# A change to a kernel

A Trainium2 kernel in Tile. Each change is traced through the code before it is run; then its result is given, and at the end why.

## The inputs

From the reference program:

~~~python
kernel_name = 'mk_seq_preln_d1_jaxref_r4_1d669d'
~~~

The reference program's inputs, by name, type and shape:

~~~text
L0_attn_x: float32 [8, 1024, 256]
L0_attn_ln_g: float32 [256]
L0_attn_ln_b: float32 [256]
L0_attn_W_in: float32 [256, 1024]
L0_attn_conv_w: float32 [512, 1, 4]
L0_attn_conv_b: float32 [512]
L0_attn_W_xproj: float32 [512, 96]
L0_attn_W_dt: float32 [64, 512]
L0_attn_b_dt: float32 [512]
L0_attn_A_log: float32 [512, 16]
L0_attn_D_param: float32 [512]
L0_attn_W_out: float32 [512, 256]
L0_ffn_Wg: float32 [256, 8]
L0_ffn_bg: float32 [8]
L0_ffn_W1: float32 [8, 256, 512]
L0_ffn_b1: float32 [8, 512]
L0_ffn_W2: float32 [8, 512, 256]
L0_ffn_b2: float32 [8, 256]
L0_ffn_gamma: float32 [256]
L0_ffn_beta: float32 [256]
~~~

## The kernel

This version passes the check below.

~~~python
from contextlib import ExitStack
import concourse.bass as bass
import concourse.tile as tile
from concourse import mybir
from concourse._compat import with_exitstack
F32 = mybir.dt.float32
F32R = mybir.dt.float32r
BF16 = mybir.dt.bfloat16
I32 = mybir.dt.int32
U32 = mybir.dt.uint32
AF = mybir.ActivationFunctionType
ALU = mybir.AluOpType
AX = mybir.AxisListType
PSUM = bass.MemoryType.PSUM
DRAM = bass.MemoryType.DRAM
B, L, DM = 8, 1024, 256
NTOK = B * L
DI = 512
NS = 16
DTR = 64
NE = 8
FF = 512
TC = 256
NCH = L // TC
NTT = NTOK // 128
EPS = 1e-5
MT = 256
NMT = (2 * NTOK + NE * (MT - 1)) // MT
RW = 260
WROW = 2308
NROW = NMT * MT
@with_exitstack
def tile_mamba_moe(
    ctx: ExitStack,
    tc: tile.TileContext,
    x, ln_g, ln_b, W_in, conv_w, conv_b, W_xproj, W_dt, b_dt, A_log, D_param, W_out,
    Wg, bg, b2, gamma, beta, wpack,
    c_ident, c_mask, c_su, c_dest, c_k33, c_desc, c_pcol, c_eidx,
    out,
):
    nc = tc.nc
    ve, se, ge, pe = nc.vector, nc.scalar, nc.gpsimd, nc.tensor
    dram = ctx.enter_context(tc.tile_pool(name="dram", bufs=1, space=DRAM))
    x1_d = dram.tile([NTOK, DM], F32, name="x1_d")
    xb_d = dram.tile([NTOK, DM], F32, name="xb_d")
    c_d = dram.tile([NS, NTOK], F32, name="c_d")
    xs_d = dram.tile([NROW, RW], F32, name="xs_d")
    o_d = dram.tile([2 * NTOK, DM], F32, name="o_d")
    keep = ctx.enter_context(tc.tile_pool(name="keep", bufs=1))
    ident = keep.tile([128, 128], F32, name="ident")
    nc.sync.dma_start(ident, c_ident)
    su = keep.tile([128, 128], F32, name="su")
    nc.sync.dma_start(su, c_su)
    ones = keep.tile([128, 128], F32, name="ones")
    ge.memset(ones, 1.0)
    mhalf = keep.tile([128, 16], F32, name="mhalf")
    ge.memset(mhalf, -0.5)
    rc = keep.tile([128, NE], F32, name="rc")
    ve.memset(rc, 0.0)
    desc = keep.tile([128, NE], F32, name="desc")
    nc.sync.dma_start(desc, c_desc)
    dest = keep.tile([128, 2, NTT], I32, name="dest")
    nc.sync.dma_start(dest, c_dest)
    eidx = keep.tile([128, NE], F32, name="eidx")
    nc.sync.dma_start(eidx, c_eidx)
    pcol = keep.tile([128, 1], F32, name="pcol")
    nc.sync.dma_start(pcol, c_pcol)
    k33 = keep.tile([128, 33], F32, name="k33")
    nc.sync.dma_start(k33, c_k33)
    alloc = keep.tile([128, NE], F32, name="alloc")
    ve.memset(alloc, 0.0)
    p0 = keep.tile([128, NE], F32, name="p0")
    ve.memset(p0, 0.0)
    tot = keep.tile([128, 1], F32, name="tot")
    ve.memset(tot, 0.0)
    pex = keep.tile([128, 1], F32, name="pex")
    ve.memset(pex, 0.0)
    def rstd(dst, var, tmp, n):
        ve.tensor_scalar(tmp, var, EPS, None, ALU.add)
        ge.tensor_tensor(dst, tmp, mhalf[:, :n], ALU.pow)
    with ExitStack() as p1:
        cst = p1.enter_context(tc.tile_pool(name="cst", bufs=1))
        wdp = p1.enter_context(tc.tile_pool(name="wdp", bufs=3, space=DRAM))
        psb = p1.enter_context(tc.tile_pool(name="psb", bufs=2, space=PSUM))
        psy = p1.enter_context(tc.tile_pool(name="psy", bufs=1, space=PSUM))
        psm = p1.enter_context(tc.tile_pool(name="psm", bufs=2, space=PSUM))
        identb = cst.tile([128, 128], BF16, name="identb")
        ve.tensor_copy(identb, ident)
        mask = cst.tile([128, 16, 4], BF16, name="mask")
        wih = cst.tile([128, 2, 2 * DI], F32R, name="wih")
        wil = cst.tile([128, 2, 2 * DI], F32R, name="wil")
        wdh = cst.tile([128, DI], F32R, name="wdh")
        wdl = cst.tile([128, DI], F32R, name="wdl")
        with tc.tile_pool(name="ld", bufs=1) as ld:
            mf = ld.tile([128, 16], F32, name="mf")
            nc.sync.dma_start(mf, c_mask)
            ve.tensor_copy(mask, mf.unsqueeze(2).broadcast_to([128, 16, 4]))
            wi = ld.tile([128, 2, 2 * DI], F32, name="wi")
            nc.sync.dma_start(wi, W_in.rearrange("(k p) f -> p k f", p=128))
            ve.tensor_copy(wih, wi)
            ve.tensor_tensor(wil, wi, wih.bitcast(F32), ALU.subtract)
            wd = ld.tile([128, DI], F32, name="wd")
            nc.sync.dma_start(wd[0:64], W_dt)
            nc.sync.dma_start(wd[64:128], W_dt)
            ve.tensor_copy(wdh, wd)
            ve.tensor_tensor(wdl, wd, wdh.bitcast(F32), ALU.subtract)
        sb1 = p1.enter_context(tc.tile_pool(name="sb1", bufs=1))
        sb2 = p1.enter_context(tc.tile_pool(name="sb2", bufs=2))
        sb3 = p1.enter_context(tc.tile_pool(name="sb3", bufs=3))
        wx = cst.tile([128, 4, 96], F32, name="wx")
        nc.sync.dma_start(wx, W_xproj.rearrange("(k p) f -> p k f", p=128))
        wo = cst.tile([128, 4, DM], F32, name="wo")
        nc.sync.dma_start(wo, W_out.rearrange("(k p) f -> p k f", p=128))
        wg = cst.tile([128, 2, NE], F32, name="wg")
        nc.sync.dma_start(wg, Wg.rearrange("(k p) f -> p k f", p=128))
        bgs = cst.tile([128, NE], F32, name="bgs")
        nc.sync.dma_start(bgs, bg.partition_broadcast(128))
        cw = cst.tile([128, 4, 4], F32, name="cw")
        nc.sync.dma_start(cw, conv_w.rearrange("(k p) o f -> p k (o f)", p=128))
        cb = cst.tile([128, 4], F32, name="cb")
        nc.sync.dma_start(cb, conv_b.rearrange("(k p) -> p k", p=128))
        bdt = cst.tile([128, 4], F32, name="bdt")
        nc.sync.dma_start(bdt, b_dt.rearrange("(k p) -> p k", p=128))
        dp = cst.tile([128, 4], F32, name="dp")
        nc.sync.dma_start(dp, D_param.rearrange("(k p) -> p k", p=128))
        lg = cst.tile([128, 2], F32, name="lg")
        nc.sync.dma_start(lg, ln_g.rearrange("(k p) -> p k", p=128))
        lb = cst.tile([128, 2], F32, name="lb")
        nc.sync.dma_start(lb, ln_b.rearrange("(k p) -> p k", p=128))
        Aneg = cst.tile([128, 4, NS], F32, name="Aneg")
        nc.sync.dma_start(Aneg, A_log.rearrange("(k p) f -> p k f", p=128))
        se.activation(Aneg, Aneg, AF.Exp)
        ve.tensor_scalar(Aneg, Aneg, -1.0, None, ALU.mult)
        st = cst.tile([128, 4, NS], F32, name="st")
        xin = cst.tile([128, 4, TC + 3], F32, name="xin")
        patt = cst.tile([128, RW], F32, name="patt")
        ve.memset(patt, 0.0)
        ve.memset(patt[:, 256:257].bitcast(I32), 2 * NTOK)
        nc.sync.dma_start(
            xs_d.rearrange("(r p) c -> p r c", p=128),
            patt.unsqueeze(1).broadcast_to([128, NROW // 128, RW]),
        )
        F = {}
        LG = {}
        def front(c):
            b, q = divmod(c, NCH)
            T0 = c * TC
            xt = sb2.tile([128, 2, DM], F32, name="xt")
            nc.sync.dma_start(xt, x[b, q * TC : (q + 1) * TC, :].rearrange("(i p) d -> p i d", p=128))
            yield
            bn = sb2.tile([128, 2, 6], F32, name="bn")
            mv = sb2.tile([128, 2, 2], F32, name="mv")
            for i in range(2):
                ve.bn_stats(bn[:, i, :], xt[:, i, :])
            for i in range(2):
                ve.bn_aggr(mv[:, i, :], bn[:, i, :])
            sc = sb2.tile([128, 6, 2], F32, name="sc")
            rstd(sc[:, 0, :], mv[:, :, 1], sc[:, 1, :], 2)
            yield
            ve.tensor_tensor(sc[:, 1, :], sc[:, 0, :], sc[:, 0, :], ALU.mult)
            ve.tensor_tensor(sc[:, 1, :], sc[:, 1, :], mv[:, :, 1], ALU.mult)
            ve.tensor_scalar(sc[:, 4, :], sc[:, 0, :], 1.0, None, ALU.add)
            ve.tensor_tensor(sc[:, 5, :], sc[:, 0, :], mv[:, :, 0], ALU.mult)
            rstd(sc[:, 2, :], sc[:, 1, :], sc[:, 3, :], 2)
            xs = sb3.tile([128, 2, DM], F32, name="xs")
            for i in range(2):
                ve.tensor_scalar(xs[:, i, :], xt[:, i, :], sc[:, 4, i : i + 1], sc[:, 5, i : i + 1], ALU.mult, ALU.subtract)
            yield
            ve.tensor_tensor(sc[:, 2, :], sc[:, 2, :], sc[:, 0, :], ALU.mult)
            for i in range(2):
                ve.tensor_scalar(xt[:, i, :], xt[:, i, :], mv[:, i, 0:1], sc[:, 2, i : i + 1], ALU.subtract, ALU.mult)
            yield
            tp = psm.tile([128, 2, TC], F32, name="pm")
            for i in range(2):
                for k in range(2):
                    pe.transpose(tp[:, k, i * 128 : (i + 1) * 128], xt[:, i, k * 128 : (k + 1) * 128], ident)
            yield
            hT = sb1.tile([128, 2, TC], F32, name="hT")
            for k in range(2):
                se.activation(hT[:, k, :], tp[:, k, :], AF.Identity, scale=lg[:, k : k + 1], bias=lb[:, k : k + 1])
            hh = sb1.tile([128, 2, TC], F32R, name="hh")
            hl = sb1.tile([128, 2, TC], F32R, name="hl")
            yield
            ve.tensor_copy(hh, hT)
            ve.tensor_tensor(hl, hT, hh.bitcast(F32), ALU.subtract)
            if q == 0:
                ve.memset(xin[:, :, 0:3], 0.0)
            else:
                ve.tensor_copy(xin[:, :, 0:3], xin[:, :, TC : TC + 3])
            yield
            usz = sb3.tile([128, 8, TC], F32, name="usz")
            u = usz[:, 0:4, :]
            pend = []
            for pr in range(4):
                pm = psm.tile([128, 2, TC], F32, name="pm")
                for j in range(2):
                    ch = (pr * 2 + j) * 128
                    n = 0
                    for k in range(2):
                        for w_, h_ in ((wil, hh), (wih, hl), (wih, hh)):
                            pe.matmul(pm[:, j, :], w_[:, k, ch : ch + 128], h_[:, k, :], start=(n == 0), stop=(n == 5))
                            n += 1
                yield
                if pr < 2:
                    se.copy(xin[:, 2 * pr : 2 * pr + 2, 3:], pm)
                else:
                    se.copy(usz[:, 2 * pr : 2 * pr + 2, :], pm)
                if pr >= 1:
                    for d in (2 * pr - 2, 2 * pr - 1) if pr < 3 else ():
                        ve.tensor_scalar(u[:, d, :], xin[:, d, 0:TC], cw[:, d, 0:1], cb[:, d : d + 1], ALU.mult, ALU.add)
                        for t in range(1, 4):
                            ve.scalar_tensor_tensor(u[:, d, :], xin[:, d, t : t + TC], cw[:, d, t : t + 1], u[:, d, :], ALU.mult, ALU.add)
            yield
            se.activation(usz, usz, AF.Silu)
            se.preload_act_table_set("natural_log_exp_and_others")
            yield
            px = psm.tile([128, 2 * TC], F32, name="pm")
            for k in range(4):
                pe.matmul(px[0:96, 0:TC], wx[:, k, :], u[:, k, :], start=(k == 0), stop=(k == 3))
            yield
            dts = sb1.tile([128, TC], F32R, name="dts")
            se.copy(dts[0:64], px[0:64, 0:TC])
            bc = sb1.tile([128, TC], F32, name="bc")
            se.copy(bc[64:96], px[64:96, 0:TC])
            nc.sync.dma_start(c_d[:, T0 : T0 + TC], bc[80:96])
            ve.tensor_tensor(dts[64:128], px[0:64, 0:TC], dts[0:64].bitcast(F32), ALU.subtract)
            yield
            delta = sb2.tile([128, 4, TC], F32, name="delta")
            w = sb1.tile([128, 4, TC], F32, name="w")
            for pr in range(2):
                pm = psm.tile([128, 2, TC], F32, name="pm")
                for j in range(2):
                    d = pr * 2 + j
                    pe.matmul(pm[:, j, :], wdl[:, d * 128 : (d + 1) * 128], dts, start=True, stop=False)
                    pe.matmul(pm[:, j, :], wdh[:, d * 128 : (d + 1) * 128], dts, start=False, stop=True)
                yield
                for j in range(2):
                    d = pr * 2 + j
                    se.activation(delta[:, d, :], pm[:, j, :], AF.Identity, bias=bdt[:, d : d + 1])
            yield
            ve.tensor_scalar(w, delta, 40.0, None, ALU.min)
            bhl = sb1.tile([128, 16, 8, 16], BF16, name="bhl")
            bq = bc[64:80].rearrange("p (k t) -> p k t", t=16)
            br = sb1.tile([128, 16, 16], F32, name="br")
            b3 = [16, 16, 3, 16]
            ve.tensor_copy(bhl[64:80, :, 0:7:3, :], bq.unsqueeze(2).broadcast_to(b3))
            ve.tensor_tensor(br[64:80], bq, bhl[64:80, :, 0, :], ALU.subtract)
            ve.tensor_copy(bhl[64:80, :, 1:8:3, :], br[64:80].unsqueeze(2).broadcast_to(b3))
            b2_ = [16, 16, 2, 16]
            ve.tensor_tensor(
                bhl[64:80, :, 2:6:3, :], br[64:80].unsqueeze(2).broadcast_to(b2_), bhl[64:80, :, 1:2, :].broadcast_to(b2_), ALU.subtract
            )
            yield
            se.activation(w, w, AF.Exp)
            se.activation(w, w, AF.Ln, bias=1.0)
            pb = psm.tile([128, 16, NS], F32, name="pm")
            for tb in range(16):
                pe.matmul(pb[:, tb, :], bhl[64:80, tb].rearrange("p c t -> p (c t)"), identb[64:80, 64:80], start=True, stop=True)
            b4 = sb2.tile([128, 16, NS], BF16, name="b4")
            yield
            ve.tensor_tensor(delta, delta, w, ALU.max)
            ge.tensor_tensor(w, delta, u, ALU.mult)
            se.copy(b4, pb)
            yield
            wt = sb1.tile([128, 3, 2, DI], BF16, name="wt")
            wr = sb1.tile([128, DI], F32, name="wr")
            w_d = wdp.tile([3, TC, DI], BF16, name="w_d")
            for i in range(2):
                pm = psm.tile([128, DI], F32, name="pm")
                for d in range(4):
                    pe.transpose(pm[:, d * 128 : (d + 1) * 128], w[:, d, i * 128 : (i + 1) * 128], ident)
                yield
                se.copy(wt[:, 0, i, :], pm)
                ve.tensor_tensor(wr, pm, wt[:, 0, i, :], ALU.subtract)
                yield
                se.copy(wt[:, 1, i, :], wr)
                ve.tensor_tensor(wt[:, 2, i, :], wr, wt[:, 1, i, :], ALU.subtract)
                for p in range(3):
                    nc.sync.dma_start(w_d[p, i * 128 : (i + 1) * 128, :], wt[:, p, i, :])
            yield
            w4 = sb2.tile([128, 16, DI], BF16, name="w4")
            for cc in range(8):
                nc.sync.dma_start(w4[16 * cc : 16 * cc + 16], w_d[cc // 3].rearrange("(k t) d -> t k d", t=16))
            F[c] = dict(u=u, sz=usz[:, 4:8, :], delta=delta, w4=w4, b4=b4, xs=xs)
            yield
        P = {}
        def pc(i):
            c, r = divmod(i, 16)
            return c, r // 4, r % 4
        def stA(i):
            c, nq, d = pc(i)
            a = sb3.tile([128, 4, TC], F32, name="a")
            for k in range(4):
                n = nq * 4 + k
                se.activation(a[:, k, :], F[c]["delta"][:, d, :], AF.Exp, scale=Aneg[:, d, n : n + 1])
            P[i] = dict(a=a)
        def stR(i):
            c, nq, d = pc(i)
            T0 = c * TC
            n0 = nq * 4
            cbc = sb2.tile([128, 4, TC], F32, name="cbc")
            nc.sync.dma_start(cbc, c_d[n0 : n0 + 4, T0 : T0 + TC].partition_broadcast(128))
            R = sb2.tile([128, 16, 16, 4], BF16, name="R")
            RS = [128, 16, 16, 4]
            ve.tensor_tensor(
                R, F[c]["b4"][:, :, n0 : n0 + 4].unsqueeze(2).broadcast_to(RS), mask.unsqueeze(1).broadcast_to(RS), ALU.mult
            )
            F[c]["R", nq] = R
            F[c]["C", nq] = cbc
        def stB(i):
            c, nq, d = pc(i)
            R = F[c]["R", nq]
            w4 = F[c]["w4"]
            pb = psb.tile([128, TC * 4], F32, name="pb")
            for tb in range(16):
                pe.matmul(
                    pb[:, tb * 64 : (tb + 1) * 64],
                    w4[:, tb, d * 128 : (d + 1) * 128],
                    R[:, tb].rearrange("p t n -> p (t n)"),
                    start=True, stop=True,
                )
            P[i]["pb"] = pb
        def stS(i):
            c, nq, d = pc(i)
            q = c % NCH
            n0 = nq * 4
            f = P[i]
            s = sb3.tile([128, 4, TC], F32, name="s")
            for k in range(4):
                init = 0.0 if q == 0 else st[:, d, n0 + k : n0 + k + 1]
                ve.tensor_tensor_scan(s[:, k, :], f["a"][:, k, :], f["pb"][:, k : TC * 4 : 4], init, ALU.mult, ALU.add)
            if q < NCH - 1:
                ve.tensor_copy(st[:, d, n0 : n0 + 4], s[:, :, TC - 1])
            p = sb3.tile([128, 4, TC], F32, name="p")
            ge.tensor_tensor(p, s, F[c]["C", nq], ALU.mult)
            f["p"] = p
        def stY(i):
            c, nq, d = pc(i)
            f = F[c]
            if nq == 0 and d == 0:
                f["ys"] = [psy.tile([128, 2, TC], F32, name=f"py{h}") for h in range(2)]
            p = P.pop(i)["p"]
            for k in range(4):
                pe.matmul(
                    f["ys"][d // 2][:, d % 2, :], ident, p[:, k, :],
                    start=(nq == 0 and k == 0 and d % 2 == 0), stop=(nq == 3 and k == 3 and d % 2 == 1),
                )
        def post(c):
            b, q = divmod(c, NCH)
            T0 = c * TC
            f = F.pop(c)
            g = sb1.tile([128, 4, TC], F32, name="g")
            for d in range(4):
                ve.scalar_tensor_tensor(g[:, d, :], f["u"][:, d, :], dp[:, d : d + 1], f["ys"][d // 2][:, d % 2, :], ALU.mult, ALU.add)
            ve.tensor_tensor(g, g, f["sz"], ALU.mult)
            yield
            po = psm.tile([128, 2, DM], F32, name="pm")
            for i in range(2):
                for d in range(4):
                    pe.matmul(po[:, i, :], g[:, d, i * 128 : (i + 1) * 128], wo[:, d, :], start=(d == 0), stop=(d == 3))
            yield
            yield
            x1 = sb2.tile([128, 2, DM], F32, name="x1")
            ve.tensor_tensor(x1, po, f["xs"], ALU.add)
            nc.sync.dma_start(x1_d[T0 : T0 + TC, :].rearrange("(i p) d -> p i d", p=128), x1)
            bn = sb2.tile([128, 2, 6], F32, name="bn2")
            mv = sb2.tile([128, 2, 2], F32, name="mv2")
            for i in range(2):
                ve.bn_stats(bn[:, i, :], x1[:, i, :])
            for i in range(2):
                ve.bn_aggr(mv[:, i, :], bn[:, i, :])
            sc = sb2.tile([128, 2, 2], F32, name="sc2")
            rstd(sc[:, 0, :], mv[:, :, 1], sc[:, 1, :], 2)
            yield
            xb = sb2.tile([128, 2, DM], F32, name="xb")
            for i in range(2):
                ve.tensor_scalar(xb[:, i, :], x1[:, i, :], mv[:, i, 0:1], sc[:, 0, i : i + 1], ALU.subtract, ALU.mult)
            nc.sync.dma_start(xb_d[T0 : T0 + TC, :].rearrange("(i p) d -> p i d", p=128), xb)
            yield
            tp = psm.tile([128, 2, TC], F32, name="pm")
            for i in range(2):
                for k in range(2):
                    pe.transpose(tp[:, k, i * 128 : (i + 1) * 128], xb[:, i, k * 128 : (k + 1) * 128], ident)
            yield
            xbT = sb1.tile([128, 2, TC], F32, name="xbT")
            se.copy(xbT, tp)
            yield
            pl = psm.tile([128, 2, NE], F32, name="pm")
            for i in range(2):
                for k in range(2):
                    pe.matmul(pl[:, i, :], xbT[:, k, i * 128 : (i + 1) * 128], wg[:, k, :], start=(k == 0), stop=(k == 1))
            yield
            yield
            if q == 0:
                LG[b] = sb2.tile([128, 8, NE], F32, name="lgt")
            ve.tensor_tensor(LG[b][:, 2 * q : 2 * q + 2, :], pl, bgs.unsqueeze(1).broadcast_to([128, 2, NE]), ALU.add)
            yield
            if q == NCH - 1:
                yield from route(b)
        def route(b):
            lgt = LG.pop(b)
            S8 = [128, 8, NE]
            O = sb1.tile([128, 2, 8, NE], F32, name="O")
            lw = sb1.tile(S8, F32, name="lw")
            t8 = sb1.tile(S8, F32, name="t8")
            mx = sb1.tile([128, 4, 8], F32, name="mx")
            db = desc.unsqueeze(1).broadcast_to(S8)
            cur = lgt
            for k in range(2):
                ve.tensor_reduce(mx[:, k, :], cur, AX.X, ALU.max)
                ve.tensor_tensor(t8, cur, mx[:, k, :].unsqueeze(2).broadcast_to(S8), ALU.is_equal)
                ve.tensor_tensor(t8, t8, db, ALU.mult)
                ve.tensor_reduce(mx[:, 2, :], t8, AX.X, ALU.max)
                ve.tensor_tensor(O[:, k], t8, mx[:, 2, :].unsqueeze(2).broadcast_to(S8), ALU.is_equal)
                if k == 0:
                    ve.tensor_scalar(t8, O[:, 0], -1.0, 1.0, ALU.mult, ALU.add)
                    ve.tensor_tensor(lw, lgt, t8, ALU.mult)
                    ve.scalar_tensor_tensor(lw, O[:, 0], -3.0e38, lw, ALU.mult, ALU.add)
                    cur = lw
            gt = sb1.tile([128, 3, 8], F32, name="gt")
            ve.tensor_tensor(gt[:, 2, :], mx[:, 1, :], mx[:, 0, :], ALU.subtract)
            se.activation(gt[:, 2, :], gt[:, 2, :], AF.Exp)
            ve.tensor_scalar(gt[:, 1, :], gt[:, 2, :], 1.0, None, ALU.add)
            ve.reciprocal(gt[:, 0, :], gt[:, 1, :])
            ve.tensor_tensor(gt[:, 1, :], gt[:, 0, :], gt[:, 2, :], ALU.mult)
            yield
            ve.tensor_tensor(t8, O[:, 0], O[:, 1], ALU.add)
            pp = psm.tile([128, 2, 8, NE], F32, name="pm")
            t8f = t8.rearrange("p i e -> p (i e)")
            pe.matmul(pp[:, 0].rearrange("p i e -> p (i e)"), su, t8f, start=True, stop=True)
            pe.matmul(pp[:, 1].rearrange("p i e -> p (i e)"), ones, t8f, start=True, stop=True)
            cs = sb1.tile([128, NE, 8], F32, name="cs")
            for e in range(NE):
                ve.tensor_tensor_scan(cs[:, e, :], ones[:, 0:8], pp[:, 1, :, e], rc[:, e : e + 1], ALU.mult, ALU.add)
            csv = cs.rearrange("p e i -> p i e")
            ve.tensor_tensor(lw, csv, pp[:, 1], ALU.subtract)
            ve.tensor_tensor(lw, lw, pp[:, 0], ALU.add)
            ve.tensor_copy(rc, cs[:, :, 7])
            yield
            pk = sb1.tile([128, NE, 33], F32, name="pk")
            v = sb1.tile([128, 8, NE], F32, name="v")
            S33 = [128, NE, 33]
            ve.tensor_tensor(pk, rc.unsqueeze(2).broadcast_to(S33), k33.unsqueeze(1).broadcast_to(S33), ALU.is_gt)
            ve.tensor_reduce(v[:, 0, :], pk, AX.X, ALU.add)
            ve.tensor_tensor(v[:, 1, :], v[:, 0, :], alloc, ALU.subtract)
            ve.tensor_tensor_scan(v[:, 2, :], ones[:, 0:NE], v[:, 1, :], tot, ALU.mult, ALU.add)
            ve.tensor_tensor(v[:, 3, :], v[:, 2, :], v[:, 1, :], ALU.subtract)
            ve.tensor_tensor(v[:, 4, :], v[:, 3, :], alloc, ALU.subtract)
            ve.tensor_scalar(v[:, 4, :], v[:, 4, :], float(MT), None, ALU.mult)
            ve.tensor_scalar(v[:, 5, :], alloc, float(MT), None, ALU.mult)
            ve.tensor_tensor(v[:, 6, :], v[:, 4, :], p0, ALU.subtract)
            O2 = sb1.tile(S8, F32, name="O2")
            ve.tensor_tensor(O2, lw, v[:, 5, :].unsqueeze(1).broadcast_to(S8), ALU.is_ge)
            ve.tensor_tensor(O2, O2, v[:, 6, :].unsqueeze(1).broadcast_to(S8), ALU.mult)
            ve.tensor_tensor(O2, O2, p0.unsqueeze(1).broadcast_to(S8), ALU.add)
            ve.tensor_tensor(lw, lw, O2, ALU.add)
            ve.tensor_scalar(v[:, 7, :], v[:, 1, :], 0.0, None, ALU.is_gt)
            ve.tensor_tensor(v[:, 7, :], v[:, 7, :], v[:, 6, :], ALU.mult)
            ve.tensor_tensor(p0, p0, v[:, 7, :], ALU.add)
            ve.tensor_copy(alloc, v[:, 0, :])
            ve.tensor_copy(tot, v[:, 2, NE - 1 : NE])
            ve.tensor_scalar(v[:, 5, :], v[:, 3, :], pcol, None, ALU.is_le)
            ve.tensor_scalar(v[:, 6, :], v[:, 2, :], pcol, None, ALU.is_gt)
            ve.tensor_tensor(v[:, 5, :], v[:, 5, :], v[:, 6, :], ALU.mult)
            ve.tensor_tensor(v[:, 5, :], v[:, 5, :], eidx, ALU.mult)
            ve.tensor_reduce(v[:, 6, 0:1], v[:, 5, :], AX.X, ALU.add)
            ve.tensor_tensor(pex, pex, v[:, 6, 0:1], ALU.add)
            pos = sb1.tile([128, 2, 8], F32, name="pos")
            for k in range(2):
                ve.tensor_tensor(t8, O[:, k], lw, ALU.mult)
                ve.tensor_reduce(pos[:, k, :], t8, AX.X, ALU.add)
            posi = sb2.tile([128, 2, 8], I32, name="posi")
            ve.tensor_copy(posi, pos)
            yield
            for i in range(8):
                row = sb2.tile([128, 2, RW], F32, name="row")
                r0 = b * L + i * 128
                for k in range(2):
                    nc.sync.dma_start(row[:, k, 0:DM], xb_d[r0 : r0 + 128, :])
                ve.memset(row[:, :, 258:260], 0.0)
                ve.tensor_copy(row[:, :, 256:257].bitcast(I32), dest[:, :, b * 8 + i : b * 8 + i + 1])
                ve.tensor_copy(row[:, :, 257:258], gt[:, 0:2, i : i + 1])
                for k in range(2):
                    ge.indirect_dma_start(
                        xs_d, bass.IndirectOffsetOnAxis(ap=posi[:, k, i : i + 1].bitcast(U32), axis=0),
                        row[:, k, :], None,
                    )
                if i % 2:
                    yield
        NC_ = B * NCH
        NP = NC_ * 16
        active = []
        def pump():
            for g_ in list(active):
                if next(g_, "end") == "end":
                    active.remove(g_)
        with tc.manual_schedule():
            for g_ in (front(0),):
                for _ in g_:
                    pass
            LEAD = 30
            for i in range(-2 - LEAD + 16, NP + 3):
                if (i + LEAD) % 16 == 0 and 1 <= (i + LEAD) // 16 < NC_:
                    active.append(front((i + LEAD) // 16))
                if 0 <= i + 2 < NP:
                    stA(i + 2)
                if 0 <= i + 1 < NP:
                    if (i + 1) % 4 == 0:
                        stR(i + 1)
                    stB(i + 1)
                if 0 <= i < NP:
                    stS(i)
                if 0 <= i - 2 < NP:
                    stY(i - 2)
                    if (i - 2) % 16 == 15:
                        active.append(post((i - 2) // 16))
                pump()
            while active:
                pump()
    with ExitStack() as p2:
        m1 = p2.enter_context(tc.tile_pool(name="m1", bufs=1))
        m2 = p2.enter_context(tc.tile_pool(name="m2", bufs=2))
        m3 = p2.enter_context(tc.tile_pool(name="m3", bufs=3))
        q1 = p2.enter_context(tc.tile_pool(name="q1", bufs=2, space=PSUM))
        gam = m1.tile([128, DM], F32, name="gam")
        nc.sync.dma_start(gam, gamma.partition_broadcast(128))
        bet = m1.tile([128, DM], F32, name="bet")
        nc.sync.dma_start(bet, beta.partition_broadcast(128))
        dg = m1.tile([128, 128], F32, name="dg")
        ve.tensor_scalar(dg, ident, pex, None, ALU.mult)
        pw = q1.tile([128, 128], F32, name="pt")
        pe.matmul(pw, ones, dg, start=True, stop=True)
        wf = m1.tile([128, 128], F32, name="wf")
        ve.tensor_scalar(wf, pw, 128.0, pcol, ALU.mult, ALU.add)
        widx = m1.tile([128, 128], I32, name="widx")
        ve.tensor_copy(widx, wf)
        for j in range(NMT):
            wpk = m2.tile([128, WROW], F32, name="wpk")
            ge.indirect_dma_start(wpk, None, wpack, bass.IndirectOffsetOnAxis(ap=widx[:, j : j + 1].bitcast(U32), axis=0))
            xs2 = m3.tile([128, 2, RW], F32, name="xs2")
            nc.sync.dma_start(xs2, xs_d[j * MT : (j + 1) * MT, :].rearrange("(h p) c -> p h c", p=128))
            whi = m2.tile([128, 2048], F32R, name="whi")
            wlo = m2.tile([128, 2048], F32R, name="wlo")
            se.copy(whi, wpk[:, 0:2048])
            ve.tensor_tensor(wlo, wpk[:, 0:2048], whi.bitcast(F32), ALU.subtract)
            pt = q1.tile([128, 2, MT], F32, name="pt")
            for h in range(2):
                for k in range(2):
                    pe.transpose(pt[:, k, h * 128 : (h + 1) * 128], xs2[:, h, k * 128 : (k + 1) * 128], ident)
            xh = m2.tile([128, 2, MT], F32R, name="xh")
            xl = m2.tile([128, 2, MT], F32R, name="xl")
            se.copy(xh, pt)
            ve.tensor_tensor(xl, pt, xh.bitcast(F32), ALU.subtract)
            hf = m2.tile([128, 4, MT], F32, name="hf")
            for f2 in range(2):
                ph = q1.tile([128, 2, MT], F32, name="ph")
                for jj in range(2):
                    fo = (f2 * 2 + jj) * 128
                    n = 0
                    for k in range(2):
                        for w_, x_ in ((wlo, xh), (whi, xl), (whi, xh)):
                            pe.matmul(ph[:, jj, :], w_[:, k * 512 + fo : k * 512 + fo + 128], x_[:, k, :], start=(n == 0), stop=(n == 5))
                            n += 1
                    se.activation(hf[:, f2 * 2 + jj, :], ph[:, jj, :], AF.Relu, bias=wpk[:, 2048 + f2 * 2 + jj : 2049 + f2 * 2 + jj])
            hhi = m2.tile([128, 4, MT], F32R, name="hhi")
            hlo = m2.tile([128, 4, MT], F32R, name="hlo")
            ve.tensor_copy(hhi, hf)
            ve.tensor_tensor(hlo, hf, hhi.bitcast(F32), ALU.subtract)
            po = q1.tile([128, 2, DM], F32, name="po")
            ob = m3.tile([128, 2, DM], F32, name="ob")
            for h in range(2):
                n = 0
                for k in range(4):
                    for h_, w_ in ((hlo, whi), (hhi, wlo), (hhi, whi)):
                        pe.matmul(po[:, h, :], h_[:, k, h * 128 : (h + 1) * 128], w_[:, 1024 + k * 256 : 1280 + k * 256], start=(n == 0), stop=(n == 11))
                        n += 1
                ve.tensor_tensor(ob[:, h, :], po[:, h, :], wpk[:, 2052:2308], ALU.add)
                ge.tensor_scalar(ob[:, h, :], ob[:, h, :], xs2[:, h, 257:258], None, ALU.mult)
                ge.indirect_dma_start(
                    o_d, bass.IndirectOffsetOnAxis(ap=xs2[:, h, 256:257].bitcast(U32), axis=0),
                    ob[:, h, :], None, bounds_check=2 * NTOK - 1, oob_is_err=False,
                )
        for i in range(NTT // 2):
            r = slice(i * 256, i * 256 + 256)
            r2 = slice(NTOK + i * 256, NTOK + i * 256 + 256)
            ld = [m2.tile([128, 2, DM], F32, name=f"ld{k}") for k in range(4)]
            for t, s_ in zip(ld, (o_d[r, :], o_d[r2, :], xb_d[r, :], x1_d[r, :])):
                nc.sync.dma_start(t, s_.rearrange("(i p) d -> p i d", p=128))
            y = m2.tile([128, 2, DM], F32, name="y")
            ve.tensor_tensor(y, ld[0], ld[1], ALU.add)
            ve.tensor_tensor(y, y, ld[2], ALU.add)
            bn = m2.tile([128, 2, 6], F32, name="bn3")
            mv = m2.tile([128, 2, 2], F32, name="mv3")
            for h in range(2):
                ve.bn_stats(bn[:, h, :], y[:, h, :])
                ve.bn_aggr(mv[:, h, :], bn[:, h, :])
            sc = m2.tile([128, 2, 2], F32, name="sc3")
            rstd(sc[:, 0, :], mv[:, :, 1], sc[:, 1, :], 2)
            for h in range(2):
                ve.tensor_scalar(y[:, h, :], y[:, h, :], mv[:, h, 0:1], sc[:, 0, h : h + 1], ALU.subtract, ALU.mult)
            S2 = [128, 2, DM]
            ge.tensor_tensor(y, y, gam.unsqueeze(1).broadcast_to(S2), ALU.mult)
            ge.tensor_tensor(ld[3], ld[3], bet.unsqueeze(1).broadcast_to(S2), ALU.add)
            ve.tensor_tensor(y, y, ld[3], ALU.add)
            nc.sync.dma_start(out.rearrange("b l d -> (b l) d")[r, :].rearrange("(i p) d -> p i d", p=128), y)
_NAMES = {
    "x": "L0_attn_x", "ln_g": "L0_attn_ln_g", "ln_b": "L0_attn_ln_b", "W_in": "L0_attn_W_in",
    "conv_w": "L0_attn_conv_w", "conv_b": "L0_attn_conv_b", "W_xproj": "L0_attn_W_xproj",
    "W_dt": "L0_attn_W_dt", "b_dt": "L0_attn_b_dt", "A_log": "L0_attn_A_log",
    "D_param": "L0_attn_D_param", "W_out": "L0_attn_W_out", "Wg": "L0_ffn_Wg", "bg": "L0_ffn_bg",
    "b2": "L0_ffn_b2", "gamma": "L0_ffn_gamma", "beta": "L0_ffn_beta",
}
def kernel(**inputs):
    import numpy as np
    import concourse.bacc as bacc
    from concourse.bass_utils import run_bass_kernel_spmd
    arrs = {k: np.ascontiguousarray(inputs[v]) for k, v in _NAMES.items()}
    W1 = np.asarray(inputs["L0_ffn_W1"]).reshape(NE, 2, 128, FF).transpose(0, 2, 1, 3).reshape(NE, 128, 1024)
    W2 = np.asarray(inputs["L0_ffn_W2"]).reshape(NE, 4, 128, DM).transpose(0, 2, 1, 3).reshape(NE, 128, 1024)
    b1 = np.asarray(inputs["L0_ffn_b1"]).reshape(NE, 4, 128).transpose(0, 2, 1)
    b2r = np.broadcast_to(np.asarray(inputs["L0_ffn_b2"])[:, None, :], (NE, 128, DM))
    arrs["wpack"] = np.ascontiguousarray(np.concatenate([W1, W2, b1, b2r], axis=2).reshape(NE * 128, WROW))
    f = np.float32
    p = np.arange(128)
    arrs["c_ident"] = np.eye(128, dtype=f)
    arrs["c_mask"] = (p[:, None] % 16 == np.arange(16)[None, :]).astype(f)
    arrs["c_su"] = (p[:, None] < p[None, :]).astype(f)
    tok = np.arange(NTT)[None, :] * 128 + p[:, None]
    arrs["c_dest"] = np.stack([tok, tok + NTOK], axis=1).astype(np.int32)
    arrs["c_k33"] = np.broadcast_to(np.arange(33, dtype=f) * MT, (128, 33)).copy()
    arrs["c_desc"] = np.broadcast_to(NE - np.arange(NE, dtype=f), (128, NE)).copy()
    arrs["c_pcol"] = p[:, None].astype(f)
    arrs["c_eidx"] = np.broadcast_to(np.arange(NE, dtype=f), (128, NE)).copy()
    nc = bacc.Bacc("TRN2", target_bir_lowering=False, num_devices=1)
    feed, args = {}, {}
    for k, a in arrs.items():
        feed["in_" + k] = a
        args[k] = nc.dram_tensor("in_" + k, a.shape, mybir.dt.from_np(a.dtype), kind="ExternalInput").ap()
    args["out"] = nc.dram_tensor("out_0_dram", (B, L, DM), F32, kind="ExternalOutput").ap()
    with tile.TileContext(nc) as tc:
        tile_mamba_moe(tc, **args)
    r = run_bass_kernel_spmd(nc, [feed], core_ids=[0])
    return r.results[0]["out_0_dram"]
~~~

## The check

Each version is built for the chip and then run in the instruction-level simulator with its race detector on. The run must end, and the outputs must be finite and agree with the reference within bounds. A version can fail by a data race, a semaphore race, a deadlock, NaN or inf, wrong values, a read of memory that it has not written, or a refusal by the build. The simulator fills memory that was never written with NaN and refuses most reads of bytes that still belong to an earlier tile. Tile gives a tile its slot at its first write; tiles of one tag take their slots in the order in which the code first writes them, while other ready work may be reordered; a deadlock over slots is found when the kernel is built. The race detector takes semaphore waits and drains, with what follows from them, as order. Queue order serves between TensorE's matmuls and transposes, except in the row-tile case below; on another engine it does not order a compute instruction's write after an earlier compute instruction's read, whatever the distance. It also counts as data races, when nothing orders them, two engines on one PSUM bank and 32-partition quadrant, reads included; two matmuls from different row tiles of one tiling mode into one bank and quadrant; and two Pool instructions in which different Q7 cores both read or both write the same 16 partitions, the cores being counted from each operand's start partition. A wait on an engine's compute instruction covers its earlier compute instructions. Most reads of SBUF or PSUM bytes last written under another tensor's name are refused, padding included.

## Change 1, to the kernel above

~~~diff
--- before.py
+++ after.py
@@ -86,27 +86,21 @@
         psm = p1.enter_context(tc.tile_pool(name="psm", bufs=2, space=PSUM))
         identb = cst.tile([128, 128], BF16, name="identb")
         ve.tensor_copy(identb, ident)
-        mask = cst.tile([128, 16, 4], BF16, name="mask")
-        wih = cst.tile([128, 2, 2 * DI], F32R, name="wih")
-        wil = cst.tile([128, 2, 2 * DI], F32R, name="wil")
-        wdh = cst.tile([128, DI], F32R, name="wdh")
-        wdl = cst.tile([128, DI], F32R, name="wdl")
+        wi = cst.tile([128, 2, 2 * DI], F32, name="wi")
+        nc.sync.dma_start(wi, W_in.rearrange("(k p) f -> p k f", p=128))
+        wd = cst.tile([64, DI], F32, name="wd")
+        nc.sync.dma_start(wd, W_dt)
+        RZ = 128 * 4096
+        rz = [dram.tile([RZ + 256], BF16, name=f"rz{k}") for k in range(3)]
         with tc.tile_pool(name="ld", bufs=1) as ld:
-            mf = ld.tile([128, 16], F32, name="mf")
-            nc.sync.dma_start(mf, c_mask)
-            ve.tensor_copy(mask, mf.unsqueeze(2).broadcast_to([128, 16, 4]))
-            wi = ld.tile([128, 2, 2 * DI], F32, name="wi")
-            nc.sync.dma_start(wi, W_in.rearrange("(k p) f -> p k f", p=128))
-            ve.tensor_copy(wih, wi)
-            ve.tensor_tensor(wil, wi, wih.bitcast(F32), ALU.subtract)
-            wd = ld.tile([128, DI], F32, name="wd")
-            nc.sync.dma_start(wd[0:64], W_dt)
-            nc.sync.dma_start(wd[64:128], W_dt)
-            ve.tensor_copy(wdh, wd)
-            ve.tensor_tensor(wdl, wd, wdh.bitcast(F32), ALU.subtract)
+            zt = ld.tile([128, 16 * 256], BF16, name="zt")
+            ge.memset(zt, 0.0)
+            for k in range(3):
+                nc.sync.dma_start(rz[k][0:RZ].rearrange("(p a) -> p a", a=4096), zt)
         sb1 = p1.enter_context(tc.tile_pool(name="sb1", bufs=1))
         sb2 = p1.enter_context(tc.tile_pool(name="sb2", bufs=2))
         sb3 = p1.enter_context(tc.tile_pool(name="sb3", bufs=3))
+        sba = p1.enter_context(tc.tile_pool(name="sba", bufs=5))
         wx = cst.tile([128, 4, 96], F32, name="wx")
         nc.sync.dma_start(wx, W_xproj.rearrange("(k p) f -> p k f", p=128))
         wo = cst.tile([128, 4, DM], F32, name="wo")
@@ -132,6 +126,12 @@
         se.activation(Aneg, Aneg, AF.Exp)
         ve.tensor_scalar(Aneg, Aneg, -1.0, None, ALU.mult)
         st = cst.tile([128, 4, NS], F32, name="st")
+        cwd = cst.tile([128, 16, 128], F32, name="cwd")
+        dgd = cst.tile([128, 4, 128], F32, name="dgd")
+        for d in range(4):
+            ve.tensor_scalar(dgd[:, d, :], ident, dp[:, d : d + 1], None, ALU.mult)
+            for t in range(4):
+                ve.tensor_scalar(cwd[:, d * 4 + t, :], ident, cw[:, d, t : t + 1], None, ALU.mult)
         xin = cst.tile([128, 4, TC + 3], F32, name="xin")
         patt = cst.tile([128, RW], F32, name="patt")
         ve.memset(patt, 0.0)
@@ -142,6 +142,9 @@
         )
         F = {}
         LG = {}
+        def rz_diag(k, cc):
+            v = rz[k][cc * 65536 : cc * 65536 + 16 * 4112].rearrange("(t r) -> t r", r=4112)
+            return v[:, 0:4096].rearrange("t (k z) -> t k z", z=256)[:, :, 0:NS]
         def front(c):
             b, q = divmod(c, NCH)
             T0 = c * TC
@@ -178,11 +181,6 @@
             hT = sb1.tile([128, 2, TC], F32, name="hT")
             for k in range(2):
                 se.activation(hT[:, k, :], tp[:, k, :], AF.Identity, scale=lg[:, k : k + 1], bias=lb[:, k : k + 1])
-            hh = sb1.tile([128, 2, TC], F32R, name="hh")
-            hl = sb1.tile([128, 2, TC], F32R, name="hl")
-            yield
-            ve.tensor_copy(hh, hT)
-            ve.tensor_tensor(hl, hT, hh.bitcast(F32), ALU.subtract)
             if q == 0:
                 ve.memset(xin[:, :, 0:3], 0.0)
             else:
@@ -190,40 +188,40 @@
             yield
             usz = sb3.tile([128, 8, TC], F32, name="usz")
             u = usz[:, 0:4, :]
-            pend = []
             for pr in range(4):
                 pm = psm.tile([128, 2, TC], F32, name="pm")
                 for j in range(2):
                     ch = (pr * 2 + j) * 128
-                    n = 0
                     for k in range(2):
-                        for w_, h_ in ((wil, hh), (wih, hl), (wih, hh)):
-                            pe.matmul(pm[:, j, :], w_[:, k, ch : ch + 128], h_[:, k, :], start=(n == 0), stop=(n == 5))
-                            n += 1
+                        pe.matmul(pm[:, j, :], wi[:, k, ch : ch + 128], hT[:, k, :], start=(k == 0), stop=(k == 1))
                 yield
                 if pr < 2:
                     se.copy(xin[:, 2 * pr : 2 * pr + 2, 3:], pm)
                 else:
                     se.copy(usz[:, 2 * pr : 2 * pr + 2, :], pm)
-                if pr >= 1:
-                    for d in (2 * pr - 2, 2 * pr - 1) if pr < 3 else ():
-                        ve.tensor_scalar(u[:, d, :], xin[:, d, 0:TC], cw[:, d, 0:1], cb[:, d : d + 1], ALU.mult, ALU.add)
-                        for t in range(1, 4):
-                            ve.scalar_tensor_tensor(u[:, d, :], xin[:, d, t : t + TC], cw[:, d, t : t + 1], u[:, d, :], ALU.mult, ALU.add)
-            yield
-            se.activation(usz, usz, AF.Silu)
+            cpm = []
+            for pr in range(2):
+                pm = psm.tile([128, 2, TC], F32, name="pm")
+                for j in range(2):
+                    d = pr * 2 + j
+                    for t in range(4):
+                        pe.matmul(pm[:, j, :], cwd[:, d * 4 + t, :], xin[:, d, t : t + TC], start=(t == 0), stop=(t == 3))
+                cpm.append(pm)
+                yield
+            for d in range(4):
+                se.activation(u[:, d, :], cpm[d // 2][:, d % 2, :], AF.Silu, bias=cb[:, d : d + 1])
+            se.activation(usz[:, 4:8, :], usz[:, 4:8, :], AF.Silu)
             se.preload_act_table_set("natural_log_exp_and_others")
             yield
             px = psm.tile([128, 2 * TC], F32, name="pm")
             for k in range(4):
                 pe.matmul(px[0:96, 0:TC], wx[:, k, :], u[:, k, :], start=(k == 0), stop=(k == 3))
             yield
-            dts = sb1.tile([128, TC], F32R, name="dts")
-            se.copy(dts[0:64], px[0:64, 0:TC])
+            dts = sb1.tile([64, TC], F32, name="dts")
+            se.copy(dts, px[0:64, 0:TC])
             bc = sb1.tile([128, TC], F32, name="bc")
             se.copy(bc[64:96], px[64:96, 0:TC])
             nc.sync.dma_start(c_d[:, T0 : T0 + TC], bc[80:96])
-            ve.tensor_tensor(dts[64:128], px[0:64, 0:TC], dts[0:64].bitcast(F32), ALU.subtract)
             yield
             delta = sb2.tile([128, 4, TC], F32, name="delta")
             w = sb1.tile([128, 4, TC], F32, name="w")
@@ -231,8 +229,7 @@
                 pm = psm.tile([128, 2, TC], F32, name="pm")
                 for j in range(2):
                     d = pr * 2 + j
-                    pe.matmul(pm[:, j, :], wdl[:, d * 128 : (d + 1) * 128], dts, start=True, stop=False)
-                    pe.matmul(pm[:, j, :], wdh[:, d * 128 : (d + 1) * 128], dts, start=False, stop=True)
+                    pe.matmul(pm[:, j, :], wd[:, d * 128 : (d + 1) * 128], dts, start=True, stop=True)
                 yield
                 for j in range(2):
                     d = pr * 2 + j
@@ -262,6 +259,8 @@
             ge.tensor_tensor(w, delta, u, ALU.mult)
             se.copy(b4, pb)
             yield
+            for cc in range(8):
+                nc.sync.dma_start(rz_diag(c % 3, cc), b4[16 * cc : 16 * cc + 16])
             wt = sb1.tile([128, 3, 2, DI], BF16, name="wt")
             wr = sb1.tile([128, DI], F32, name="wr")
             w_d = wdp.tile([3, TC, DI], BF16, name="w_d")
@@ -281,7 +280,9 @@
             w4 = sb2.tile([128, 16, DI], BF16, name="w4")
             for cc in range(8):
                 nc.sync.dma_start(w4[16 * cc : 16 * cc + 16], w_d[cc // 3].rearrange("(k t) d -> t k d", t=16))
-            F[c] = dict(u=u, sz=usz[:, 4:8, :], delta=delta, w4=w4, b4=b4, xs=xs)
+            R = sb2.tile([128, 16, 16, 16], BF16, name="R")
+            nc.sync.dma_start(R.rearrange("p a b c -> p (a b c)"), rz[c % 3][0:RZ].rearrange("(p a) -> p a", a=4096))
+            F[c] = dict(R=R, u=u, sz=usz[:, 4:8, :], delta=delta, w4=w4, b4=b4, xs=xs)
             yield
         P = {}
         def pc(i):
@@ -289,7 +290,7 @@
             return c, r // 4, r % 4
         def stA(i):
             c, nq, d = pc(i)
-            a = sb3.tile([128, 4, TC], F32, name="a")
+            a = sba.tile([128, 4, TC], F32, name="a")
             for k in range(4):
                 n = nq * 4 + k
                 se.activation(a[:, k, :], F[c]["delta"][:, d, :], AF.Exp, scale=Aneg[:, d, n : n + 1])
@@ -300,23 +301,17 @@
             n0 = nq * 4
             cbc = sb2.tile([128, 4, TC], F32, name="cbc")
             nc.sync.dma_start(cbc, c_d[n0 : n0 + 4, T0 : T0 + TC].partition_broadcast(128))
-            R = sb2.tile([128, 16, 16, 4], BF16, name="R")
-            RS = [128, 16, 16, 4]
-            ve.tensor_tensor(
-                R, F[c]["b4"][:, :, n0 : n0 + 4].unsqueeze(2).broadcast_to(RS), mask.unsqueeze(1).broadcast_to(RS), ALU.mult
-            )
-            F[c]["R", nq] = R
             F[c]["C", nq] = cbc
         def stB(i):
             c, nq, d = pc(i)
-            R = F[c]["R", nq]
+            R = F[c]["R"]
             w4 = F[c]["w4"]
             pb = psb.tile([128, TC * 4], F32, name="pb")
             for tb in range(16):
                 pe.matmul(
                     pb[:, tb * 64 : (tb + 1) * 64],
                     w4[:, tb, d * 128 : (d + 1) * 128],
-                    R[:, tb].rearrange("p t n -> p (t n)"),
+                    R[:, tb, :, nq * 4 : nq * 4 + 4],
                     start=True, stop=True,
                 )
             P[i]["pb"] = pb
@@ -329,30 +324,49 @@
             for k in range(4):
                 init = 0.0 if q == 0 else st[:, d, n0 + k : n0 + k + 1]
                 ve.tensor_tensor_scan(s[:, k, :], f["a"][:, k, :], f["pb"][:, k : TC * 4 : 4], init, ALU.mult, ALU.add)
-            if q < NCH - 1:
-                ve.tensor_copy(st[:, d, n0 : n0 + 4], s[:, :, TC - 1])
-            p = sb3.tile([128, 4, TC], F32, name="p")
+            p = f["a"]
             ge.tensor_tensor(p, s, F[c]["C", nq], ALU.mult)
             f["p"] = p
+            f["s"] = s
+        def stC(i):
+            c, nq, d = pc(i)
+            if c % NCH < NCH - 1:
+                se.copy(st[:, d, nq * 4 : nq * 4 + 4], P[i]["s"][:, :, TC - 1])
         def stY(i):
             c, nq, d = pc(i)
             f = F[c]
             if nq == 0 and d == 0:
-                f["ys"] = [psy.tile([128, 2, TC], F32, name=f"py{h}") for h in range(2)]
+                f["ys"] = [psy.tile([128, DI], F32, name=f"py{h}") for h in range(2)]
             p = P.pop(i)["p"]
-            for k in range(4):
-                pe.matmul(
-                    f["ys"][d // 2][:, d % 2, :], ident, p[:, k, :],
-                    start=(nq == 0 and k == 0 and d % 2 == 0), stop=(nq == 3 and k == 3 and d % 2 == 1),
-                )
+            for h in range(2):
+                for k in range(4):
+                    pe.matmul(
+                        f["ys"][h][:, d * 128 : (d + 1) * 128], p[:, k, h * 128 : (h + 1) * 128], ident,
+                        start=(nq == 0 and k == 0 and d == 0), stop=(nq == 3 and k == 3 and d == 3), is_transpose=True,
+                    )
         def post(c):
             b, q = divmod(c, NCH)
             T0 = c * TC
             f = F.pop(c)
+            ysb = sb1.tile([128, 2, DI], F32, name="ysb")
+            for h in range(2):
+                se.copy(ysb[:, h, :], f["ys"][h])
+            yield
             g = sb1.tile([128, 4, TC], F32, name="g")
-            for d in range(4):
-                ve.scalar_tensor_tensor(g[:, d, :], f["u"][:, d, :], dp[:, d : d + 1], f["ys"][d // 2][:, d % 2, :], ALU.mult, ALU.add)
-            ve.tensor_tensor(g, g, f["sz"], ALU.mult)
+            for hp in range(2):
+                pg = psm.tile([128, 2, TC], F32, name="pm")
+                for j in range(2):
+                    d = hp * 2 + j
+                    pe.matmul(pg[:, j, :], dgd[:, d, :], f["u"][:, d, :], start=(j == 0), stop=False)
+                for j in range(2):
+                    d = hp * 2 + j
+                    for h in range(2):
+                        pe.matmul(
+                            pg[:, j, h * 128 : (h + 1) * 128], ysb[:, h, d * 128 : (d + 1) * 128], ident,
+                            start=False, stop=(j == 1 and h == 1), is_transpose=True,
+                        )
+                yield
+                ve.tensor_tensor(g[:, 2 * hp : 2 * hp + 2, :], pg, f["sz"][:, 2 * hp : 2 * hp + 2, :], ALU.mult)
             yield
             po = psm.tile([128, 2, DM], F32, name="pm")
             for i in range(2):
@@ -360,7 +374,7 @@
                     pe.matmul(po[:, i, :], g[:, d, i * 128 : (i + 1) * 128], wo[:, d, :], start=(d == 0), stop=(d == 3))
             yield
             yield
-            x1 = sb2.tile([128, 2, DM], F32, name="x1")
+            x1 = sb1.tile([128, 2, DM], F32, name="x1")
             ve.tensor_tensor(x1, po, f["xs"], ALU.add)
             nc.sync.dma_start(x1_d[T0 : T0 + TC, :].rearrange("(i p) d -> p i d", p=128), x1)
             bn = sb2.tile([128, 2, 6], F32, name="bn2")
@@ -372,7 +386,7 @@
             sc = sb2.tile([128, 2, 2], F32, name="sc2")
             rstd(sc[:, 0, :], mv[:, :, 1], sc[:, 1, :], 2)
             yield
-            xb = sb2.tile([128, 2, DM], F32, name="xb")
+            xb = sb1.tile([128, 2, DM], F32, name="xb")
             for i in range(2):
                 ve.tensor_scalar(xb[:, i, :], x1[:, i, :], mv[:, i, 0:1], sc[:, 0, i : i + 1], ALU.subtract, ALU.mult)
             nc.sync.dma_start(xb_d[T0 : T0 + TC, :].rearrange("(i p) d -> p i d", p=128), xb)
@@ -510,6 +524,8 @@
                     stB(i + 1)
                 if 0 <= i < NP:
                     stS(i)
+                if 0 <= i - 1 < NP:
+                    stC(i - 1)
                 if 0 <= i - 2 < NP:
                     stY(i - 2)
                     if (i - 2) % 16 == 15:
~~~

### Trace

1. The diff, in order.
   - `mask`, `wih`, `wil`, `wdh`, `wdl` go. `wi` and a 64-partition `wd` move from `ld` to `cst` as F32.
   - DRAM `rz0..2` of 524288+256 BF16 appear, zeroed from `zt`.
   - Pool `sba` with five bufs is added. So are `cwd`, `dgd` and `rz_diag`.
   - `hh`, `hl` and one yield go. The in-projection and dt matmuls become plain F32, the conv moves from VectorE to F32 matmuls, and two `pm` tiles are held in `cpm`.
   - `rz_diag` stores are added, and R becomes [128,16,16,16], one per chunk, loaded from `rz`.
   - `a` moves to `sba` and `p` becomes `a` in place. `stC` copies the state on ScalarE.
   - `stY` and `post` use transpose-mode matmuls, with `ysb` and two `pg` tiles. `x1` and `xb` move to `sb1`.

2. Are the `rz_diag` indices right? Element (t,k,z) sits at cc*65536 + t*4112 + k*256 + z. With p = 16cc+t this is p*4096 + k*256 + t*16 + z, so R[p,k,t,n] = b4[p,k,n] exactly where t = p%16. This is the old mask. For cc=7 the slice ends at 458752+65792 = 524544 = RZ+256. The largest element named is 524287. The 256 tail elements are never read, and `zt` wrote the rest. The repeated diagonal overwrites the same places. This closes.

3. Does `stB` read the right columns? `R[:, tb, :, nq * 4 : nq * 4 + 4]` is 16x4 = 64 columns in t,n order, as `pb` expects. It closes.

4. Do the transposes accumulate properly? The stationary operand is data and the moving one `ident`, giving data.T. In `pg` only j=0 starts; the j=1 columns find their bits cleared and overwrite, then the transposes add. The Trainium skill (PSUM) says that 1- and 2-byte transposes never accumulate, and that an fp32 transpose sets the bits. These are F32. `ys` starts once per bank, at d=0, k=0. `ysb` is read at `h*128` blocks with d columns, which restores channel-by-token. No fault follows.

5. Is `a` with five bufs enough? Iteration i writes a(i+2), and a(i-2) is read later in the same iteration, so i-2..i+2 are live: five. a(i-3) was read one iteration before. `s` with three bufs is read by `stC` one iteration later. Both hold.

6. Pump steps. `front(c)` takes step s at i = 16c-30+s-1. New steps: tp at 5, hT at 6, projections at 7..10, `cpm` at 11 and 12, Silu at 13, px at 14, dt at 16..18, pb at 20, i=0 transposes at 22, i=1 at 24, F[c] at 27 (i=16c-4, before `stA` at 16c-2). `post(c)` begins at i=16c+17: ysb r1, pg r2 and r3, product r4, po r5, x1 r7, tp r9, pl r11.

7. Do the two `pm` slots jam? At s=22 `po` and the next front's `tp` are live and a third `pm` is written. Their readers are on VectorE and ScalarE and do not need that third tile. The old version has the same shape there: post's tp and the next front's tp were live when the i=0 transposes came. `cpm` at s=11 and 12 coincides with r12 and r13 of the older post, which write no `pm`. At s=24 the blocked tile waits only for readers on other engines, whose inputs precede it on TensorE. No cycle is found here.

8. Does `xs` with three bufs still fit? xs(c+3) is first written in front step 3, i = 16(c+3)-30+2 = 16c+20. xs(c) is last read by `ve.tensor_tensor(x1, po, f["xs"], ALU.add)`. Before, this was r4, i = 16c+20, and the post came earlier in the pump list, so the read preceded the write. Now it is r7, i = 16c+23. For c=0, xs(3) is written at i=20 while xs(0), xs(1), xs(2) hold all slots, and xs(0) is read at i=23. Both instructions are on VectorE. If the code's order stands under `tc.manual_schedule()`, the write waits for a later instruction of its own queue: a slot deadlock.

9. SBUF space. Old `cst` loses 20608 bytes and gains 20480. `sb1` nets +4096, `sb2` +12288-8192, `sb3` -24576, `sba` +20480. That is a growth of 3968. The total, padded to 32 bytes:
   - keep: 1536+64+32+32+512+32+32+160+128 = 2528.
   - cst: 256+8192+2048+1536+4096+64+32+64+160+512+8192+2048+4160+1056 = 32416.
   - sb1: hT 2048, dts 1024, bc 1024, w 4096, bhl 4096, br 1024, wt 6144, wr 2048, ysb 4096, g 4096, x1, xb, xbT 6144, routing tiles 3136, giving 38976.
   - sb2: xt 2048, bn/mv/sc 160, delta 4096, b4 512, w4 16384, R 8192, cbc 4096, bn2/mv2/sc2 128, lgt 256, posi 64, row 2080 = 38016, twice 76032.
   - sb3: (2048+8192+4096)*3 = 43008.
   - sba: 5*4096 = 20480.

   The sum is 213440. The Trainium skill (SBUF) gives 224 KiB less 16 KiB of descriptor scratch, about 208 KiB = 212992. The excess is 448 bytes.

10. Does padding explain the excess? The rounding comes to 240 bytes in the single-buffered pools and 192 in `sb2`, 432 in all. Unpadded, the sum is 213008, still 16 over. The `ld` pool is closed before `sb1` opens, so it is not counted. The old total, 209472, fitted.

11. Remaining places. `cwd[:, d*4+t]` with `xin[:, d, t:t+TC]` gives the same conv, and the bias `cb` goes into Silu. `dts` and `wd` both start at partition 0 with 64 rows. `py0` and `py1` are read at 16c+17 and rewritten at 16c+18. These close.

12. Weighing. Two faults stand, both at build time. The space total is over by a narrow margin and depends on the exact size of the carveout. The `xs` slot cycle depends on the code's order being kept on VectorE. The space refusal would be met before slots are scheduled, so it ranks first, with the deadlock close behind. The forecast is a refusal by the build for lack of SBUF space.

Verdict before the run: the build refuses it (chance of passing: 8 in 100).

### Result

The version was refused by the build.

~~~text
ValueError: Not enough space for pool "sba" with 20 kb per partition, max_allocated=0 in MemoryType.SB. There was 19.40625 kb per partition left
  Pool allocated at kernel.py:103
  line 657, in kernel: tile_mamba_moe(tc, **args)
~~~

## Trying a fix

Step 9 found this fault: pool "sba" asks 20 kb for five `a` slots and has 19.40625 kb left, 608 bytes short where the step counted 448. Step 8's `xs` cycle would show next, and a fourth `xs` slot adds 2048, so 2656 bytes must be freed.

~~~diff
--- before.py
+++ after.py
@@ -98,7 +98,15 @@
             for k in range(3):
                 nc.sync.dma_start(rz[k][0:RZ].rearrange("(p a) -> p a", a=4096), zt)
+            patt = ld.tile([128, RW], F32, name="patt")
+            ve.memset(patt, 0.0)
+            ve.memset(patt[:, 256:257].bitcast(I32), 2 * NTOK)
+            nc.sync.dma_start(
+                xs_d.rearrange("(r p) c -> p r c", p=128),
+                patt.unsqueeze(1).broadcast_to([128, NROW // 128, RW]),
+            )
         sb1 = p1.enter_context(tc.tile_pool(name="sb1", bufs=1))
         sb2 = p1.enter_context(tc.tile_pool(name="sb2", bufs=2))
         sb3 = p1.enter_context(tc.tile_pool(name="sb3", bufs=3))
+        xsp = p1.enter_context(tc.tile_pool(name="xsp", bufs=4))
         sba = p1.enter_context(tc.tile_pool(name="sba", bufs=5))
         wx = cst.tile([128, 4, 96], F32, name="wx")
@@ -134,11 +142,4 @@
                 ve.tensor_scalar(cwd[:, d * 4 + t, :], ident, cw[:, d, t : t + 1], None, ALU.mult)
         xin = cst.tile([128, 4, TC + 3], F32, name="xin")
-        patt = cst.tile([128, RW], F32, name="patt")
-        ve.memset(patt, 0.0)
-        ve.memset(patt[:, 256:257].bitcast(I32), 2 * NTOK)
-        nc.sync.dma_start(
-            xs_d.rearrange("(r p) c -> p r c", p=128),
-            patt.unsqueeze(1).broadcast_to([128, NROW // 128, RW]),
-        )
         F = {}
         LG = {}
@@ -166,5 +167,5 @@
             ve.tensor_tensor(sc[:, 5, :], sc[:, 0, :], mv[:, :, 0], ALU.mult)
             rstd(sc[:, 2, :], sc[:, 1, :], sc[:, 3, :], 2)
-            xs = sb3.tile([128, 2, DM], F32, name="xs")
+            xs = xsp.tile([128, 2, DM], F32, name="xs")
             for i in range(2):
                 ve.tensor_scalar(xs[:, i, :], xt[:, i, :], sc[:, 4, i : i + 1], sc[:, 5, i : i + 1], ALU.mult, ALU.subtract)
@@ -218,8 +219,6 @@
                 pe.matmul(px[0:96, 0:TC], wx[:, k, :], u[:, k, :], start=(k == 0), stop=(k == 3))
             yield
-            dts = sb1.tile([64, TC], F32, name="dts")
-            se.copy(dts, px[0:64, 0:TC])
             bc = sb1.tile([128, TC], F32, name="bc")
-            se.copy(bc[64:96], px[64:96, 0:TC])
+            se.copy(bc[0:96], px[0:96, 0:TC])
             nc.sync.dma_start(c_d[:, T0 : T0 + TC], bc[80:96])
             yield
@@ -230,5 +229,5 @@
                 for j in range(2):
                     d = pr * 2 + j
-                    pe.matmul(pm[:, j, :], wd[:, d * 128 : (d + 1) * 128], dts, start=True, stop=True)
+                    pe.matmul(pm[:, j, :], wd[:, d * 128 : (d + 1) * 128], bc[0:64], start=True, stop=True)
                 yield
                 for j in range(2):
@@ -239,12 +238,11 @@
             bhl = sb1.tile([128, 16, 8, 16], BF16, name="bhl")
             bq = bc[64:80].rearrange("p (k t) -> p k t", t=16)
-            br = sb1.tile([128, 16, 16], F32, name="br")
             b3 = [16, 16, 3, 16]
             ve.tensor_copy(bhl[64:80, :, 0:7:3, :], bq.unsqueeze(2).broadcast_to(b3))
-            ve.tensor_tensor(br[64:80], bq, bhl[64:80, :, 0, :], ALU.subtract)
-            ve.tensor_copy(bhl[64:80, :, 1:8:3, :], br[64:80].unsqueeze(2).broadcast_to(b3))
+            ve.tensor_tensor(bq, bq, bhl[64:80, :, 0, :], ALU.subtract)
+            ve.tensor_copy(bhl[64:80, :, 1:8:3, :], bq.unsqueeze(2).broadcast_to(b3))
             b2_ = [16, 16, 2, 16]
             ve.tensor_tensor(
-                bhl[64:80, :, 2:6:3, :], br[64:80].unsqueeze(2).broadcast_to(b2_), bhl[64:80, :, 1:2, :].broadcast_to(b2_), ALU.subtract
+                bhl[64:80, :, 2:6:3, :], bq.unsqueeze(2).broadcast_to(b2_), bhl[64:80, :, 1:2, :].broadcast_to(b2_), ALU.subtract
             )
             yield
~~~

Folding `dts` into `bc` frees 1024 bytes, writing the `br` remainder over `bq` another 1024, and moving `patt` into `ld` 1056: 3104 against 2656, so 448 remain. Four `xs` slots put the next reuse at i = 16c+36, after the read at 16c+23. The `pm` waits, recounted, end on readers that need nothing behind the blocked write. What remains is the untested transpose accumulation and the overlapping `rz` views. Chance of passing: 74 in 100.

The patched version passed the check.

The run confirms that the pools now fit and that the patched version passes the whole check; it was not run on a chip. The patch cures the fault. It keeps the five `a` slots and every aim of the change, and gives up the separate `dts` and `br` tiles, which adds some ordering on `bc`, and the lasting place of `patt`, whose bytes later tiles may take once its DMA has read them. No run tested the `xs` hunk alone, so the slot cycle that it is meant to remove is not proven.

## Why change 1 failed

The deciding rule is capacity: pools open together must fit in one partition. The Trainium skill (SBUF) gives about 208 KiB once the descriptor scratch is taken off, and the build's message gives what is actually left. Before the change the counted total of 209472 bytes lay below that limit, and `ld` closed before the later pools opened.

On a chip. The build refuses this version, so no program exists and nothing reaches a chip.

The trace in hindsight. The forecast was right. Steps 9 and 10 decided it. Step 9 is false in "The excess is 448 bytes": the message gives 20480 - 19872 = 608. Its tile sizes recount to 213440, so 160 bytes lie outside them, and the printed lines do not say where. Step 10's "still 16 over" rests on the same 212992 limit; with those 160 bytes it is 176.

Step 8's slot cycle recounts: `xs` of chunk 3 is written at i=20 and that of chunk 0 read at i=23, with three slots. It was not run, since the refusal came first. The patched version lacks it: with four slots the next reuse of chunk 0's slot comes at i=36.

The first result settles only the space doubt. The pass of the patched version also answers steps 2 to 4 and 7 for this check: the `rz` views, the transpose accumulation and the two `pm` slots hold.

To carry over. When a change near the SBUF limit widens tiles or adds slots to a pool, add up in padded bytes every pool open at the same time, and treat a total within a few hundred bytes of the nominal limit as undecided, since here 160 bytes lay outside the count. When it puts more yields before a tile's last read, recount its slots too.
